# A change to a kernel

A Trainium2 kernel in raw Bass. Each change is traced through the code before it is run; then its result is given, and at the end why.

## The inputs

The reference program's inputs, by name, type and shape:

~~~text
x: float32 [2, 1024, 256]
cond_1024: float32 [2, 256]
L0_cond_w_q: float32 [256, 256]
L0_cond_b_q: float32 [256]
L0_cond_w_k: float32 [256, 256]
L0_cond_b_k: float32 [256]
L0_cond_w_v: float32 [256, 256]
L0_cond_b_v: float32 [256]
L0_cond_w_o: float32 [256, 256]
L0_cond_b_o: float32 [256]
L0_cond_w_f1: float32 [256, 1024]
L0_cond_b_f1: float32 [1024]
L0_cond_w_f2: float32 [1024, 256]
L0_cond_b_f2: float32 [256]
L0_cond_w_ada: float32 [256, 1536]
L0_cond_b_ada: float32 [1536]
~~~

## The kernel

This version passes the check below. Parts that the changes do not touch are left out, as marked.

~~~python
import math
from contextlib import ExitStack
import numpy as np
import concourse.bass as bass
from concourse import mybir
F32 = mybir.dt.float32
F16 = mybir.dt.float16
I32 = mybir.dt.int32
ALU = mybir.AluOpType
ACT = mybir.ActivationFunctionType
AX_X = mybir.AxisListType.X
P = 128
B, S, D, H, FF = 2, 1024, 256, 16, 1024
HD = D // H
KD = D // P
KF = FF // P
TILES = B * S // P
TB = TILES // B
CH = 2
# ... lines 20 to 26 left out
UT = QW // P
LAYER_UNITS = TILES // UT
EPS = 1e-7
EPS2 = EPS * EPS
MAX_TANH = float(np.float32(1.0 - 1e-5))
A = math.atanh(MAX_TANH)
# ... lines 33 to 35 left out
assert C * C > H and A * A / math.sqrt(HD) < 60
SH1, SC1, G1, SH2, SC2, G2 = range(6)
def _atanh_series():
    w = (0.5 - 0.5 * np.cos(np.pi * (np.arange(2000) + 0.5) / 2000)) / 9
    fit = np.polynomial.chebyshev.Chebyshev.fit(w, np.arctanh(np.sqrt(w)) / np.sqrt(w), 4)
    return [float(c) for c in fit.convert(kind=np.polynomial.Polynomial).coef]
ATANH = _atanh_series()
def group(g):
    n = H // HG
# ... lines 45 to 48 left out
ORDER = key_tile_order()
LAST = [ORDER.index((g, KT - 1)) for g in range(GROUPS)]
STAGES = [(g, *part) for part in ((0, 4), (4, 6), (6, KT)) for g in range(2)] + \
    [(g, 0, KT) for g in range(2, GROUPS)]
def timeline():
    fill = {}
# ... lines 55 to 61 stand in the diff
    out += [("uT", 1), ("za", 1), ("zv", 1), ("zb", 1), ("foldF", 0), ("qkT", 0), ("qkT", 1)]
    out += [("split", 1), ("parts", 1), ("foldF", 1), ("foldB", 0)]
    out += [("uT", 2), ("za", 2), ("zv", 2), ("zb", 2), ("qkT", 2), ("qkT", 3)]
    out += [("stage", 0), ("stage", 1), ("sums_zero", 0)]
    put(0, ("split", 2))
    put(4, ("parts", 2))
    put(6, ("uT", 3))
    put(7, ("za", 3))
    put(8, ("zv", 3))
    put(9, ("zb", 3))
    put(10, ("qkT", 4))
    put(11, ("qkT", 5), ("stage", 2), ("stage", 3))
    put(12, ("split", 3))
    put(14, ("parts", 3))
    put(21, ("qkT", 6))
# ... lines 77 to 82 stand in the diff
        put(n + QKT_STEPS[0], ("qkT", 2 * c))
        put(n + QKT_STEPS[1], ("qkT", 2 * c + 1))
    def layers(v, n, d):
        for kind, later in LAYER_STEPS:
            m = {"oT": 2, "y": 2, "u2T": 2, "ff": UT}.get(kind, 1)
            for i in range(m):
                put(n + (later + i * (2 if kind == "ff" else 1)) * d, (kind, m * v + i))
    for v, n in enumerate(LAYERS_AT):
        layers(v, n, LAYERS_PACE)
    layers(LAYER_UNITS - 1, UNITS + 8, 1)
    for n in range(UNITS):
        out.append(("exp", n))
        if n % KTU == KTU - 1 and n >= 2 * KTU - 1:
            out.append(("sums", n // KTU - 1))
        for g in range(GROUPS):
            if n == KTU * LAST[g] + 5:
                out.append(("acc", g))
# ... lines 100 to 109 left out
PROJ_STEPS = (("u", 0), ("u_sq", 2), ("uT", 4), ("za", 6), ("zv", 8), ("zb", 9), ("split", 11), ("parts", 14))
QKT_STEPS = (20, 22)
LAYER_STEPS = (("oT", 0), ("y", 2), ("gy", 4), ("mid", 7), ("mid_tanh", 9), ("x1", 10), ("x1_norm", 14),
               ("x1_rstd", 18), ("u2", 21), ("u2_norm", 24), ("u2T", 24), ("ff", 26), ("end", 33), ("end_y", 36),
               ("end_norm", 39), ("end_tanh", 42))
LAYERS_AT = (74, 138, 202)
LAYERS_PACE = 1.2
TIMELINE = timeline()
SCORES, SUMS = 2, 6
def bank_of(kind, n):
    early = n < 2 if kind == "zb" else n < 4
    return {
        "ada": lambda: SUMS + 1 if n == 0 else SCORES + n - 1, "uT": lambda: 0, "za": lambda: 1, "zv": lambda: 0,
        "zb": lambda: SUMS + 1 if early else 1, "foldT": lambda: SUMS, "foldF": lambda: SUMS,
        "foldB": lambda: SUMS, "qT": lambda: SCORES + 2 * (n % 2) if early else 0,
# ... lines 125 to 130 stand in the diff
        keys = {"qkT": ("kT", "qT")}.get(kind, (kind,))
        if kind in ("ada", "uT", "za", "zv", "zb", "foldT", "foldF", "foldB", "qkT", "accT", "oT", "y", "u2T", "ff"):
            for key in keys:
                bank = bank_of(key, n)
                at[key, n] = (bank, count[bank])
                count[bank] += 1
    return at, count
BANK_USE, BANK_USES = uses_of_banks()
def build(nc, x, cond_t, w_ada, b_ada, w_qkv, b_qkv, w_o, b_o, w_f1, b_f1, b_f1_cols, w_f2, b_f2, out):
    with ExitStack() as ctx:
        def sb(name, shape, dt=F32):
            return ctx.enter_context(nc.sbuf_tensor(name, shape, dt))
        def sem(name):
            return ctx.enter_context(nc.semaphore(name))
        x_sb = sb("x_sb", [P, TILES, D])
        qT = sb("qT", [P, B, H // 2, S], F16)
        kT = sb("kT", [P, B, H // 2, S], F16)
        kz = sb("kz", [P, 2, HG, S], F16)
        v1 = sb("v1", [P, TILES, H, HD + 1])
        probs = sb("probs", [P, RING, HG, QW])
        attn0 = sb("attn0", [P, TB, D])
        accT = sb("accT", [P, QW])
        wo_sb = sb("wo_sb", [P, KD, D])
        fg = sb("fg", [P, KD, 2 * D])
        fg_row = sb("fg_row", [P, 2 * D])
        wqkv_sb = sb("wqkv_sb", [P, KD, 3 * D])
        bqkv_sb = sb("bqkv_sb", [P, 3 * D])
        bo_sb = sb("bo_sb", [P, D])
        b2_sb = sb("b2_sb", [P, D])
        mods = sb("mods", [P, B, 6, D])
        identf = sb("identf", [P, P])
# ... lines 162 to 168 stand in the diff
        sq = proj[:, 2560:4096].rearrange("p (t n) -> p t n", t=CH)
        q_parts = proj[:, 2560:3584].bitcast(F16).rearrange("p (h s e) -> p h s e", s=4, e=HD)
        k_parts = proj[:, 3584:4608].bitcast(F16).rearrange("p (h s e) -> p h s e", s=4, e=HD)
        q_used = qT[:].bitcast(F32)[:, 0, :, 0:D]
        y_sb, x1 = q_used[:, 0:UT], q_used[:, UT:2 * UT]
        u2 = lay[:, 0]
        tT = lay[:, 1].rearrange("p t (k m) -> p t k m", k=KD)
        gz = lay[:, 1]
# ... lines 177 to 181 left out
        u_batch = k_later[:, 0:TB * D].rearrange("p (t d) -> p t d", d=D)
        bada_sb = k_later[:, TB * D:TB * D + 6 * D]
        w1_sb = attn0[:].rearrange("p t d -> p (t d)").rearrange("p (k n) -> p k n", k=KD)
        attn1 = kT[:, 0].rearrange("p h s -> p (h s)").bitcast(F32)[:, 0:TB * D].rearrange("p (t d) -> p t d", d=D)
        attn = [attn0[:], attn1]
        dump = mods[:, 0, SH1:SC1 + 1]
        def u_of(c):
            return u_batch[:, CH * c:CH * (c + 1)] if CH * c < TB else u_two
        at = [0]
        def cols(n):
            at[0] += n
            return small[:, at[0] - n:at[0]]
        stats = cols(2 * TILES).rearrange("p (t s) -> p t s", s=2)
        x_n2, x_rstd, b1_n2 = cols(TILES), cols(TILES), cols(1)
        cols(1)
        cond_sb = cols(KD * B).rearrange("p (k b) -> p k b", k=KD)
        b1c_sb = cols(KF)
        bn = cols(6 * TB).rearrange("p (t s) -> p t s", s=6)
        rowt = [cols(TB) for _ in range(11)]
        usq, ru, clip_t = cols(TB), cols(TB), cols(TB)
        W3 = CH * 3 * (H + 1)
        ss, rn, split_t = cols(W3), cols(W3), cols(W3)
        rden = cols(UT * HG).rearrange("p (t h) -> p t h", h=HG)
# ... lines 205 to 211 stand in the diff
        acc_ps = ctx.enter_context(nc.psum_tensor("acc_ps", [P, 2, QW], F32))
        banks = [wk_ps[:, 0], wk_ps[:, 1], sc_ps[:, 0, 0], sc_ps[:, 0, 1], sc_ps[:, 1, 0], sc_ps[:, 1, 1],
                 acc_ps[:, 0], acc_ps[:, 1]]
        ld_x = [sem(f"ld_x{i}") for i in range(4)]
        ld_cond, ld_bada = sem("ld_cond"), sem("ld_bada")
        ld_ada = [sem(f"ld_ada{i}") for i in range(3)]
        ld_qkv, ld_bqkv, ld_o, ld_bo = sem("ld_qkv"), sem("ld_bqkv"), sem("ld_o"), sem("ld_bo")
        ld_f1, ld_f2, ld_b1, ld_b1c, ld_b2 = sem("ld_f1"), sem("ld_f2"), sem("ld_b1"), sem("ld_b1c"), sem("ld_b2")
        consts = sem("consts")
        bank_full = [sem(f"bank{i}_full") for i in range(8)]
        bank_free = [sem(f"bank{i}_free") for i in range(8)]
        u_ready = sem("u_ready")
        usq_ready = sem("usq_ready")
        zsq_ready = sem("zsq_ready")
        parts_ready = sem("parts_ready")
        kz_ready = [sem(f"kz{i}_ready") for i in range(6)]
        values_ready = sem("values_ready")
        sums_zeroed = sem("sums_zeroed")
        scores_ready = sem("scores_ready")
        probs_ready = sem("probs_ready")
        sums_done = sem("sums_done")
        acc_ready = sem("acc_ready")
        gy_ready = sem("gy_ready")
        ysq_ready = sem("ysq_ready")
        u2_ready, u2sq_ready = sem("u2_ready"), sem("u2sq_ready")
# ... lines 237 to 242 stand in the diff
            bank, use = BANK_USE[key, n]
            eng.wait_ge(bank_full[bank], use + 1)
            return banks[bank], bank_free[bank]
        def drained(eng, key, n):
            bank, use = BANK_USE[key, n]
# ... lines 248 to 253 stand in the diff
            for i in range(2):
                sp.dma_start(x_sb[:, 4 * i:4 * i + 4], x[:, 4 * i:4 * i + 4]).then_inc(ld_x[i], 16)
            for i in range(3):
                sp.dma_start(ada_sb[:, :, 512 * i:512 * (i + 1)], w_ada[:, :, 512 * i:512 * (i + 1)]
                             ).then_inc(ld_ada[i], 16)
# ... lines 259 to 261 left out
            for i in range(2, 4):
                sp.dma_start(x_sb[:, 4 * i:4 * i + 4], x[:, 4 * i:4 * i + 4]).then_inc(ld_x[i], 16)
            sp.dma_start(wo_sb[:], w_o).then_inc(ld_o, 16)
            for kind, n in TIMELINE:
                if kind == "stage":
                    g, t0, t1 = STAGES[n]
                    b, _, hg = group(g)
# ... lines 269 to 272 left out
                    for t in range(t0, t1):
                        drained(sp, "kT", TB * b + t)
                    for odd in range(2):
                        rows = slice(64 * odd, 64 * odd + 64)
                        sp.dma_start(kz[rows, g % 2, odd::2, P * t0:P * t1],
                                     kT[rows, b, 2 * hg:2 * hg + 2, P * t0:P * t1]).then_inc(kz_sem(n), 16)
                elif kind == "end_tanh":
                    sp.wait_ge(out_ready, n + 1)
                    sp.dma_start(out[:, UT * n:UT * (n + 1)], u2).then_inc(stored, 16)
            sp.wait_ge(stored, 16 * LAYER_UNITS)
        @block.gpsimd
        def _(pool):
            n = 0
            for t in (identf, ident):
                pool.memset(t[:], 0.0).then_inc(pool_chain, 1)
                n += 1
                pool.wait_ge(pool_chain, n)
                pool.affine_select(out=t[:], in_=t[:], compare_op=ALU.not_equal, fill=1.0, base=0,
# ... lines 291 to 296 stand in the diff
            act.dma_start(bqkv_sb[:], b_qkv.partition_broadcast(P)).then_inc(ld_bqkv, 16)
            act.dma_start(b1c_sb, b_f1_cols).then_inc(ld_b1c, 16)
            act.dma_start(b1_sb, b_f1.partition_broadcast(P)).then_inc(ld_b1, 16)
            act.dma_start(bo_sb[:], b_o.partition_broadcast(P)).then_inc(ld_bo, 16)
            act.dma_start(b2_sb[:], b_f2.partition_broadcast(P)).then_inc(ld_b2, 16)
            def square(a, junk, total):
                return act.activation(junk, a, ACT.Square, accum_out=total)
            def copy(o, key, n):
# ... lines 305 to 307 left out
                if len(o.shape) == 3:
                    bank = bank.rearrange("p (h m) -> p h m", m=o.shape[2])
                act.activation(o, bank, ACT.Copy).then_inc(freed, 1)
            chain = 0
            tanhs = 0
            for kind, n in TIMELINE:
                if kind == "u_all":
                    for t in range(TB):
                        act.wait_ge(u_ready, t + 1)
                        square(u_batch[:, t], lay[:, t // UT, t % UT], usq[:, t:t + 1]).then_inc(usq_ready, 1)
                elif kind == "u_sq":
                    act.wait_ge(u_ready, CH * (n + 1))
                    for t in range(CH):
                        square(u_two[:, t], sq[:, 0, D * t:D * (t + 1)], usq[:, t:t + 1]).then_inc(usq_ready, 1)
# ... lines 322 to 327 left out
                elif kind == "foldB":
                    copy(fg_row[:], kind, n)
                    act.wait_ge(ld_b1, 16)
                    square(b1_sb, b1_sb, b1_n2).then_inc(b1sq_ready, 1)
                elif kind == "split":
                    for t in range(CH):
                        drained(act, ("zv", "zb")[t], n)
                        act.activation(sq[:, t], z[:, t], ACT.Square).then_inc(zsq_ready, 1)
                elif kind == "qkT" and n < TB:
                    copy(kT[:, 0, :, P * n:P * (n + 1)], "kT", n)
                    copy(qT[:, 0, :, P * n:P * (n + 1)], "qT", n)
                elif kind == "exp":
# ... lines 340 to 343 left out
                    act.activation(probs[:, kt % RING, 2 * (n % 2):2 * (n % 2) + 2], sc_ps[:, n % 2],
                                   ACT.Exp, scale=1.0 / math.sqrt(HD)).then_inc(probs_ready, 1)
                elif kind == "mid":
                    act.wait_ge(gy_ready, 2 * n + 1)
                    if n:
                        act.wait_ge(stored, 16 * n)
                    for i, (a, total) in enumerate(((y_sb, s1), (x1, s2))):
                        for t in range(UT):
                            last = square(a[:, t], (u2, gz)[i][:, t], total[:, t:t + 1])
                    last.then_inc(ysq_ready, 1)
# ... lines 354 to 360 stand in the diff
                    for i, (a, total) in enumerate(((y_sb, s1), (gz, s2))):
                        for t in range(UT):
                            if i:
                                act.wait_ge(act_chain, chain - UT + 1 + t)
                            last = square(a[:, t], u2[:, t], total[:, t:t + 1])
                            if not i:
                                last.then_inc(act_chain, 1)
                                chain += 1
                    last.then_inc(ysq_ready, 1)
                elif kind in ("mid_tanh", "end_tanh"):
                    tanhs += 1
                    act.wait_ge(norm_ready, tanhs)
                    act.activation(tanh_out, tanh_in, ACT.Tanh).then_inc(tanh_ready, 1)
        @block.tensor
        def _(pe):
# ... lines 376 to 391 left out
            for kind, n in TIMELINE:
# ... lines 393 to 419 left out
                elif kind == "uT":
                    bank, filled = take(kind, n)
                    pe.wait_ge(u_ready, CH * (n + 1))
                    if n == 0:
                        pe.wait_ge(consts, 4)
                    turn(bank, [u_of(n)[:, t] for t in range(CH)]).then_inc(filled, 1)
                elif kind == "za":
                    if n == 0:
                        pe.wait_ge(ld_qkv, 16)
                    drained(pe, "uT", n)
# ... lines 430 to 440 left out
                elif kind == "qkT":
                    pe.wait_ge(parts_ready, n // CH + 1)
# ... lines 443 to 464 left out
                elif kind == "sums":
                    g, kt = ORDER[n]
                    b, _, hg = group(g)
# ... lines 468 to 472 left out
                    if g in (0, GROUPS // 2) and kt % CH == 0:
                        pe.wait_ge(values_ready, (TB * b + kt) // CH + 1)
# ... lines 475 to 485 left out
                elif kind == "oT":
                    drained(pe, "accT", (H // HG) * (n // 2 + 1) - 1)
                    bank, filled = take(kind, n)
                    turn(bank, [attn[2 * n // TB][:, (2 * n + t) % TB] for t in range(2)]).then_inc(filled, 1)
                elif kind == "y":
                    if n == 0:
                        pe.wait_ge(ld_o, 16)
                    drained(pe, "oT", n)
# ... lines 494 to 498 left out
                elif kind == "u2T":
                    pe.wait_ge(u2_ready, n // 2 + 1)
                    bank, filled = take(kind, n)
                    turn(bank, [u2[:, 2 * (n % 2) + t] for t in range(2)]).then_inc(filled, 1)
                elif kind == "ff":
                    if n == 0:
                        drained(pe, "foldB", 0)
                    drained(pe, "u2T", n // 2)
                    bank, filled = take(kind, n)
# ... lines 508 to 543 stand in the diff
                link(dve.reciprocal(q, om))
                link(stt(q, n, 1.0, q, ALU.add, ALU.mult))
                link(ts(e2.bitcast(I32), q.bitcast(I32), 0x7F800000, ALU.bitwise_and))
                mark(ts(p1, e2, 1.0, ALU.add))
                mark(ts(m1, e2, -1.0, ALU.mult, 1.0, ALU.add))
                link(ts(q.bitcast(I32), e2.bitcast(I32), 23, ALU.logical_shift_right))
                mark(tt(num, n, p1, ALU.mult))
                mark(tt(den, n, m1, ALU.mult))
                link(ts(q, q.bitcast(I32), 127.0, ALU.subtract, math.log(2.0) / 2, ALU.mult))
                mark(tt(num, num, m1, ALU.add))
                link(tt(den, den, p1, ALU.add))
                link(dve.reciprocal(den, den))
                link(tt(num, num, den, ALU.mult))
                link(tt(den, num, num, ALU.mult))
                link(ts(om, den, ATANH[-1], ALU.mult))
# ... lines 559 to 565 stand in the diff
                link(tt(t1, mean, mean, ALU.mult))
# ... lines 567 to 594 stand in the diff
                    if t < w:
                        first.append(mark(stt(o(t), rows(t), st(t), scale, ALU.subtract, ALU.mult)))
                    if t:
                        after(first[t - 1])
                        row = stt(o(t - 1), o(t - 1), rstd(t - 1), shift, ALU.mult, ALU.add)
                        if each or t == w:
# ... lines 601 to 629 stand in the diff
            dve.wait_ge(ld_bada, 16)
            for part in (SC1, SC2):
                mark(ts(bada_sb[:, D * part:D * (part + 1)], bada_sb[:, D * part:D * (part + 1)], 1.0, ALU.add))
            for i in range(2):
# ... lines 634 to 642 stand in the diff
                       bada_sb[:, 512 * (n % 3):512 * (n % 3 + 1)], ALU.add).then_inc(freed, 1)
                elif kind == "x_stats":
                    for i in range(2 * n, 2 * n + 2):
                        dve.wait_ge(ld_x[i], 16)
# ... lines 647 to 668 stand in the diff
                elif kind in ("za", "zv", "zb"):
                    if n == 0:
                        dve.wait_ge(ld_bqkv, 16)
                    t0 = CH * n if CH * n < TB else 0
                    bank, freed = full(dve, kind, n)
# ... lines 674 to 679 stand in the diff
                        mark(stt(z[:, 0, 2 * D:], bank[:, 0:D], ru[:, t0:t0 + 1], bqkv_sb[:, 2 * D:],
                                 ALU.mult, ALU.add))
                        stt(z[:, 1, 2 * D:], bank[:, D:2 * D], ru[:, t0 + 1:t0 + 2], bqkv_sb[:, 2 * D:],
                            ALU.mult, ALU.add).then_inc(freed, 1)
                    else:
                        stt(z[:, 1, 0:2 * D], bank, ru[:, t0 + 1:t0 + 2], bqkv_sb[:, 0:2 * D],
                            ALU.mult, ALU.add).then_inc(freed, 1)
                elif kind == "split":
                    if n:
                        dve.wait_ge(values_ready, n)
                    nh = CH * 3 * H
                    for t in range(CH):
                        dve.wait_ge(zsq_ready, CH * n + t + 1)
                        link(dve.tensor_reduce(ss[:, 3 * H * t:3 * H * (t + 1)],
# ... lines 694 to 705 stand in the diff
                                  f[:, t, 0:2 * H].unsqueeze(2).to_broadcast([P, 2 * H, HD]), ALU.mult))
                          for t in range(CH)]
                    his = []
                    for t in range(CH):
                        after(qk[t])
                        for s, parts in ((0, q_parts), (1, k_parts)):
                            his.append(mark(dve.tensor_copy(
                                parts[:, H * t:H * (t + 1), 0],
                                z[:, t, D * s:D * (s + 1)].rearrange("p (h e) -> p h e", e=HD))))
                    los = []
                    for t in range(CH):
                        for s, parts, lo in ((0, q_parts, 2), (1, k_parts, 1)):
                            after(his[2 * t + s])
                            los.append(mark(tt(parts[:, H * t:H * (t + 1), lo],
                                               z[:, t, D * s:D * (s + 1)].rearrange("p (h e) -> p h e", e=HD),
                                               parts[:, H * t:H * (t + 1), 0], ALU.subtract)))
                    mark(dve.tensor_copy(q_parts[:, :, 1], q_parts[:, :, 0]))
# ... lines 723 to 733 stand in the diff
                        dve.tensor_copy(dst[:, 1, :, P * (n - TB):P * (n - TB + 1)],
                                        bank.bitcast(F16).rearrange("p (h m) -> p h m", m=P)).then_inc(freed, 1)
                elif kind == "sums_zero":
                    for i in range(SUMS, 8):
                        dve.wait_ge(bank_free[i], BANK_USES[i])
# ... lines 739 to 744 left out
                elif kind == "accT":
# ... lines 746 to 748 left out
                    link(dve.reciprocal(rden, rows[:, :, :, HD]))
                    o = attn[b][:, UT * qh:UT * (qh + 1), HG * HD * hg:HG * HD * (hg + 1)]
                    tt(o.rearrange("p t (h e) -> p t h e", e=HD), rows[:, :, :, 0:HD],
                       rden.unsqueeze(3).to_broadcast([P, UT, HG, HD]), ALU.mult).then_inc(freed, 1)
# ... lines 753 to 756 left out
                elif kind == "y":
                    if n == 0:
                        dve.wait_ge(ld_bo, 16)
                    bank, freed = full(dve, kind, n)
                    mark(stt(y_sb[:, 2 * (n % 2)], bank[:, 0:D], 1.0 / C, bo_sb[:], ALU.mult, ALU.add))
                    stt(y_sb[:, 2 * (n % 2) + 1], bank[:, D:], 1.0 / C, bo_sb[:], ALU.mult, ALU.add).then_inc(freed, 1)
                elif kind == "gy":
                    drained(dve, "y", 2 * n + 1)
# ... lines 765 to 780 stand in the diff
                        xa[t] = mark(stt(x1[:, t], x1[:, t], b_[:, t:t + 1], y_sb[:, t], ALU.mult, ALU.add))
                    after(xa[-1])
# ... lines 783 to 824 stand in the diff
                    for t in range(UT):
                        after(rows[t])
                        rows[t] = mark(stt(y_sb[:, t], y_sb[:, t], r2[:, t:t + 1], gz[:, t], ALU.mult, ALU.add))
# ... lines 828 to 842 stand in the diff
                        after(xa[t])
                        last = stt(u2[:, t], gz[:, t], b_[:, t:t + 1], y_sb[:, t], ALU.mult, ALU.add)
# ... lines 845 to 850 stand in the diff
    import concourse.bacc as bacc
    from concourse.bass_utils import run_bass_kernel_spmd
    def rows(w):
        w = np.asarray(w)
        return np.ascontiguousarray(w.reshape(-1, P, w.shape[-1]).transpose(1, 0, 2))
# ... lines 856 to 858 left out
    arrays = {
        "in_x": rows(np.asarray(x).reshape(B * S, D)),
# ... lines 861 to 877 left out
~~~

## The check

Each version is built for the chip and then run in the instruction-level simulator with its race detector on. The run must end, and the outputs must be finite and agree with the reference within bounds. A version can fail by a data race, a semaphore race, a deadlock, NaN or inf, wrong values, a read of memory that it has not written, or a refusal by the build. The simulator fills memory that was never written with NaN and refuses most reads of bytes that still belong to an earlier tile.

## Change 1, to the kernel above

~~~diff
--- before.py
+++ after.py
@@ -55,7 +55,7 @@
     def put(unit, *jobs):
         for job in jobs:
             fill.setdefault(int(unit), []).append(job)
-    out = [("ada", 0), ("ada_add", 0)] + [("ada", i) for i in range(1, 6)] + [("u_all", 0)]
+    out = [("ada", 0), ("ada_add", 0)] + [("ada", i) for i in range(1, 6)] + [("x_rstd", 0), ("u_all", 0)]
     out += [("uT", 0), ("za", 0), ("zv", 0), ("zb", 0)] + [("ada_add", i) for i in range(1, 6)]
     out += [("split", 0), ("parts", 0)]
     out += [("foldT", i) for i in range(4)]
@@ -77,6 +77,7 @@
     put(22, ("qkT", 7), ("stage", 4), ("stage", 5))
     put(23, ("x_stats", 1))
     put(25, ("x_norm", 1))
+    put(29, ("x_rstd", 1))
     for c, n in zip(range(TB // CH, TILES // CH), PROJ_AT):
         for kind, later in PROJ_STEPS:
             put(n + later, (kind, c))
@@ -125,6 +126,7 @@
         "kT": lambda: SCORES + 1 + 2 * (n % 2) if early else 1, "accT": lambda: n % 2,
         "oT": lambda: n % 2, "y": lambda: n % 2, "u2T": lambda: n % 2, "ff": lambda: n % 2,
     }[kind]()
+TOKEN_STEPS = ("x_rstd", "u_all", "u_sq", "x1_rstd", "mid", "mid_tanh", "u2_norm", "end", "end_norm", "end_tanh")
 def uses_of_banks():
     at, count = {}, [0] * 8
     for kind, n in TIMELINE:
@@ -162,7 +164,7 @@
         ident = sb("ident", [P, P], F16)
         proj = sb("proj", [P, 4608])
         lay = sb("lay", [P, 2, UT, D])
-        small = sb("small", [P, 664])
+        small = sb("small", [P, 696])
         u_two = proj[:, 0:512].rearrange("p (t d) -> p t d", t=CH)
         uT = proj[:, 512:1024].rearrange("p (t k m) -> p t k m", t=CH, k=KD)
         z = proj[:, 1024:2560].rearrange("p (t n) -> p t n", t=CH)
@@ -205,7 +207,7 @@
         s12, rs12, ts12 = cols(2 * UT), cols(2 * UT), cols(2 * UT)
         s1, s2, r_, r_s2 = s12[:, 0:UT], s12[:, UT:], rs12[:, 0:UT], rs12[:, UT:]
         s3, n_, al, y2, p_, a_, b_, t_, n2_1, rstd1, r2, usq2, d1, d2, r1 = (cols(UT) for _ in range(15))
-        tanh_in, tanh_out = cols(UT), cols(UT)
+        tanh_in, tanh_out, clip2_t = cols(UT), cols(UT), cols(UT)
         st1 = cols(2 * UT).rearrange("p (t s) -> p t s", s=2)
         wk_ps = ctx.enter_context(nc.psum_tensor("wk_ps", [P, 2, 512], F32))
         sc_ps = ctx.enter_context(nc.psum_tensor("sc_ps", [P, 2, 2, QW], F32))
@@ -237,6 +239,13 @@
         norm_ready, tanh_ready = sem("norm_ready"), sem("tanh_ready")
         out_ready, stored = sem("out_ready"), sem("stored")
         b1sq_ready = sem("b1sq_ready")
+        logs_ready = sem("logs_ready")
+        rstd_ready = sem("rstd_ready")
+        ru_ready = sem("ru_ready")
+        heads_ready = sem("heads_ready")
+        dots_ready = sem("dots_ready")
+        ab_ready = sem("ab_ready")
+        r2_ready, r1_ready = sem("r2_ready"), sem("r1_ready")
         dve_chain, pool_chain, act_chain = sem("dve_chain"), sem("pool_chain"), sem("act_chain")
         block = ctx.enter_context(nc.Block())
         def full(eng, key, n):
@@ -248,6 +257,79 @@
             eng.wait_ge(bank_free[bank], use + 1)
         def kz_sem(stage):
             return kz_ready[stage if stage < 6 else STAGES[stage][0] % 2]
+        def on_pool(kind, n):
+            return (kind in ("x_rstd", "u_sq") and n > 0
+                    or kind in TOKEN_STEPS and kind not in ("x_rstd", "u_all", "u_sq") and n < LAYER_UNITS - 1)
+        def token_step(work, kind, n):
+            eng, mark, link, ts, mul, add = work.eng, work.mark, work.link, work.ts, work.mul, work.add
+            def mobius_norm():
+                link(ts(s12, s12, EPS2, ALU.max))
+                work.rsqrt(rs12, s12, ts12)
+                mark(ts(r_, r_, A, ALU.mult, 1.0, ALU.min))
+                link(mul(n_, s2, r_s2))
+                mul(tanh_in, n_, r_).then_inc(norm_ready, 1)
+            def mobius_factors(x2, tanhs):
+                mark(ts(b_, x2, -1.0, ALU.mult, 1.0, ALU.add))
+                mark(ts(p_, s3, 2.0, ALU.mult))
+                eng.wait_ge(tanh_ready, tanhs)
+                link(mul(al, tanh_out, r_s2))
+                mark(mul(y2, al, al))
+                mark(mul(p_, p_, al))
+                link(mul(b_, b_, al))
+                mark(mul(y2, y2, s2))
+                link(ts(p_, p_, 1.0, ALU.add))
+                mark(add(a_, p_, y2))
+                link(mul(t_, x2, y2))
+                link(add(t_, t_, p_))
+                ts(t_, t_, EPS, ALU.max).then_inc(ab_ready, 1)
+            if kind in ("x_rstd", "x1_rstd"):
+                eng.wait_ge(logs_ready, n + 1 if kind == "x_rstd" else B + n + 1)
+                st, rstd = ((stats[:, TB * n:TB * (n + 1)], x_rstd[:, TB * n:TB * (n + 1)]) if kind == "x_rstd"
+                            else (st1, rstd1))
+                w = st.shape[1]
+                t2, s = rowt[1][:, 0:w], rowt[3][:, 0:w]
+                t1, t0 = rowt[0][:, 0:w], rowt[2][:, 0:w]
+                link(mul(s, s, t2))
+                link(mul(t1, s, s))
+                link(mul(t1, t1, st[:, :, 1]))
+                link(ts(t1, t1, 1e-6, ALU.add))
+                work.rsqrt(t2, t1, t0)
+                mul(rstd, s, t2).then_inc(rstd_ready, 1)
+            elif kind in ("u_all", "u_sq"):
+                w = TB if kind == "u_all" else CH
+                eng.wait_ge(usq_ready, TB if kind == "u_all" else CH * (n + 1))
+                if kind == "u_sq":
+                    drained(eng, "zb", n - 1)
+                work.clip(ru[:, 0:w], usq[:, 0:w], clip_t[:, 0:w]).then_inc(ru_ready, 1)
+            elif kind == "mid":
+                eng.wait_ge(ysq_ready, 2 * n + 1)
+                mobius_norm()
+            elif kind == "mid_tanh":
+                eng.wait_ge(dots_ready, 3 * n + 1)
+                mobius_factors(x_n2[:, UT * n:UT * (n + 1)], 2 * n + 1)
+            elif kind == "u2_norm":
+                eng.wait_ge(u2sq_ready, n + 1)
+                work.clip(r2, usq2, clip2_t).then_inc(r2_ready, 1)
+            elif kind == "end":
+                eng.wait_ge(r2_ready, n + 1)
+                eng.wait_ge(dots_ready, 3 * n + 2)
+                drained(eng, "ff", UT * n + UT - 1)
+                mark(mul(d2, d2, r2))
+                link(mul(clip2_t, r2, r2))
+                link(mul(d1, d1, clip2_t))
+                mark(ts(d2, d2, 2.0, ALU.mult))
+                link(add(d1, d1, d2))
+                if n == 0:
+                    eng.wait_ge(b1sq_ready, 1)
+                link(ts(d1, d1, b1_n2, ALU.add))
+                link(work.clip(r1, d1, clip2_t))
+                mul(r2, r1, r2).then_inc(r1_ready, 1)
+            elif kind == "end_norm":
+                eng.wait_ge(ysq_ready, 2 * n + 2)
+                mobius_norm()
+            elif kind == "end_tanh":
+                eng.wait_ge(dots_ready, 3 * n + 3)
+                mobius_factors(n2_1, 2 * n + 2)
         @block.sync
         def _(sp):
             sp.dma_start(cond_sb, cond_t).then_inc(ld_cond, 16)
@@ -291,6 +373,20 @@
                                    pattern=[[-1, P]], channel_multiplier=1).then_inc(consts, 1)
             pool.memset(v1[:, :, :, HD:HD + 1], 1.0).then_inc(consts, 1)
             pool.memset(kz[:].bitcast(F32), 0.0).then_inc(consts, 1)
+            work = Work(pool, pool_chain, pool=True)
+            work.count = n
+            for kind, n in TIMELINE:
+                if on_pool(kind, n):
+                    token_step(work, kind, n)
+                elif kind == "parts":
+                    pool.wait_ge(heads_ready, n + 1)
+                    f = ss[:, 0:CH * 3 * H].rearrange("p (t h) -> p t h", t=CH)
+                    values = [work.tt(v1[:, CH * n + t, :, 0:HD],
+                                      z[:, t, 2 * D:3 * D].rearrange("p (h e) -> p h e", e=HD),
+                                      f[:, t, 2 * H:3 * H].unsqueeze(2).to_broadcast([P, H, HD]), ALU.mult)
+                              for t in range(CH)]
+                    work.mark(values[0])
+                    values[1].then_inc(values_ready, 1)
         @block.scalar
         def _(act):
             act.dma_start(bada_sb, b_ada.partition_broadcast(P)).then_inc(ld_bada, 16)
@@ -354,7 +450,7 @@
                 elif kind == "u2_norm":
                     act.wait_ge(u2_ready, n + 1)
                     for t in range(UT):
-                        last = square(u2[:, t], gz[:, t], usq2[:, t:t + 1])
+                        last = square(u2[:, t], y_sb[:, t], usq2[:, t:t + 1])
                     last.then_inc(u2sq_ready, 1)
                 elif kind == "end_norm":
                     act.wait_ge(gy_ready, 2 * n + 2)
@@ -508,36 +604,20 @@
                     product(bank, lambda k: tT[:, n % UT, k], lambda k: fg[:, k]).then_inc(filled, 1)
         @block.vector
         def _(dve):
-            count = [0]
-            def mark(ins):
-                count[0] += 1
-                ins.then_inc(dve_chain, 1)
-                return count[0]
-            def after(n):
-                dve.wait_ge(dve_chain, n)
-            def link(ins):
-                after(mark(ins))
-            def tt(o, a, b, op):
-                return dve.tensor_tensor(o, a, b, op)
-            def ts(o, a, s1, op1, s2=None, op2=None):
-                if op2 is None:
-                    return dve.tensor_scalar(o, a, s1, None, op1)
-                return dve.tensor_scalar(o, a, s1, s2, op1, op2)
-            def stt(o, a, s, b, op1, op2):
-                return dve.scalar_tensor_tensor(o, a, s, b, op1, op2)
-            dumps = [0, 0]
-            def dot(a, b, o):
-                if dumps[-2]:
-                    after(dumps[-2])
-                ins = dve.tensor_tensor_reduce(dump[:, len(dumps) % 2], a, b, 1.0, 0.0, ALU.mult, ALU.add, o)
-                dumps.append(mark(ins))
-                return dumps[-1]
-            def rsqrt(y, a, t):
-                link(ts(y.bitcast(I32), a.bitcast(I32), -0.5, ALU.mult, float(0x5F3759DF), ALU.add))
-                for _ in range(3):
-                    link(tt(t, y, y, ALU.mult))
-                    link(stt(t, t, -0.5, a, ALU.mult, ALU.mult))
-                    link(stt(y, t, 1.5, y, ALU.add, ALU.mult))
+            work = Work(dve, dve_chain)
+            mark, after, link, tt, ts, stt = work.mark, work.after, work.link, work.tt, work.ts, work.stt
+            def dots(a, b, o, uses):
+                if uses > 1:
+                    dve.wait_ge(dots_ready, uses - 1)
+                done = []
+                for t in range(UT):
+                    if t >= 2:
+                        after(done[t - 2])
+                    ins = dve.tensor_tensor_reduce(dump[:, t % 2], a(t), b(t), 1.0, 0.0, ALU.mult, ALU.add,
+                                                   o[:, t:t + 1])
+                    if t < UT - 1:
+                        done.append(mark(ins))
+                ins.then_inc(dots_ready, 1)
             def atanh(o, n, w):
                 om, q, e2, p1, m1, num, den = (t[:, 0:w] for t in rowt[4:11])
                 link(ts(om, n, -1.0, ALU.mult, 1.0, ALU.add))
@@ -559,7 +639,7 @@
                 for c in ATANH[-2:0:-1]:
                     link(stt(om, om, c, den, ALU.add, ALU.mult))
                 link(stt(om, om, ATANH[0], num, ALU.add, ALU.mult))
-                link(tt(o, om, q, ALU.add))
+                return tt(o, om, q, ALU.add)
             def row_norm(st, n2, w):
                 t1, t2, n, s = (t[:, 0:w] for t in rowt[0:4])
                 mean, var = st[:, :, 0], st[:, :, 1]
@@ -567,28 +647,16 @@
                 link(tt(t1, t1, var, ALU.add))
                 mark(ts(n2, t1, float(D), ALU.mult))
                 link(ts(t1, t1, float(D), ALU.mult, EPS2, ALU.max))
-                rsqrt(t2, t1, n)
+                work.rsqrt(t2, t1, n)
                 link(tt(n, t1, t2, ALU.mult))
                 link(ts(n, n, MAX_TANH, ALU.min))
-                atanh(s, n, w)
-            def row_rstd(st, rstd, w):
-                t1, t2, n, s = (t[:, 0:w] for t in rowt[0:4])
-                link(tt(s, s, t2, ALU.mult))
-                link(tt(t1, s, s, ALU.mult))
-                link(tt(t1, t1, st[:, :, 1], ALU.mult))
-                link(ts(t1, t1, 1e-6, ALU.add))
-                rsqrt(t2, t1, n)
-                link(tt(rstd, s, t2, ALU.mult))
+                atanh(s, n, w).then_inc(logs_ready, 1)
             def row_stats(st, rows, w):
                 last = [mark(dve.bn_stats(bn[:, t], rows[:, t])) for t in range(w)]
                 for t in range(w):
                     after(last[t])
                     last[t] = mark(dve.bn_aggr(st[:, t], bn[:, t]))
                 after(last[-1])
-            def clip(r, n2, t):
-                link(ts(n2, n2, EPS2, ALU.max))
-                rsqrt(r, n2, t)
-                link(ts(r, r, A, ALU.mult, 1.0, ALU.min))
             def modulate(o, rows, st, rstd, scale, shift, w, u_sem, each):
                 first = []
                 for t in range(w + 1):
@@ -601,29 +669,8 @@
                             row.then_inc(u_sem, 1)
                         else:
                             mark(row)
-            def mobius_norm():
-                link(ts(s12, s12, EPS2, ALU.max))
-                rsqrt(rs12, s12, ts12)
-                mark(ts(r_, r_, A, ALU.mult, 1.0, ALU.min))
-                link(tt(n_, s2, r_s2, ALU.mult))
-                link(tt(n_, n_, r_, ALU.mult))
-                ts(tanh_in, n_, EPS, ALU.max).then_inc(norm_ready, 1)
-            def mobius_factors(x2, tanhs):
-                dve.wait_ge(norm_ready, tanhs)
-                mark(ts(b_, x2, -1.0, ALU.mult, 1.0, ALU.add))
-                link(dve.reciprocal(n_, tanh_in))
-                link(tt(n_, n_, r_, ALU.mult))
-                dve.wait_ge(tanh_ready, tanhs)
-                link(tt(al, tanh_out, n_, ALU.mult))
-                mark(tt(y2, al, al, ALU.mult))
-                mark(stt(p_, s3, 2.0, al, ALU.mult, ALU.mult))
-                link(tt(b_, b_, al, ALU.mult))
-                mark(tt(y2, y2, s2, ALU.mult))
-                link(ts(p_, p_, 1.0, ALU.add))
-                mark(tt(a_, p_, y2, ALU.add))
-                link(tt(t_, x2, y2, ALU.mult))
-                link(tt(t_, t_, p_, ALU.add))
-                link(ts(t_, t_, EPS, ALU.max))
+            def mobius_ab(uses):
+                dve.wait_ge(ab_ready, uses)
                 link(dve.reciprocal(t_, t_))
                 mark(tt(a_, a_, t_, ALU.mult))
                 link(tt(b_, b_, t_, ALU.mult))
@@ -634,9 +681,9 @@
                 dve.wait_ge(ld_x[i], 16)
             row_stats(stats[:, 0:TB], x_sb[:, 0:TB], TB)
             row_norm(stats[:, 0:TB], x_n2[:, 0:TB], TB)
-            row_rstd(stats[:, 0:TB], x_rstd[:, 0:TB], TB)
-            tanhs = 0
             for kind, n in TIMELINE:
+                if kind in TOKEN_STEPS and not on_pool(kind, n) and kind not in ("u_all", "end_tanh"):
+                    token_step(work, kind, n)
                 if kind == "ada_add":
                     bank, freed = full(dve, "ada", n)
                     tt(mods[:, n // 3, 2 * (n % 3):2 * (n % 3) + 2].rearrange("p m d -> p (m d)"), bank,
@@ -647,22 +694,19 @@
                     row_stats(stats[:, TB * n:TB * (n + 1)], x_sb[:, TB * n:TB * (n + 1)], TB)
                 elif kind == "x_norm":
                     row_norm(stats[:, TB * n:TB * (n + 1)], x_n2[:, TB * n:TB * (n + 1)], TB)
-                    row_rstd(stats[:, TB * n:TB * (n + 1)], x_rstd[:, TB * n:TB * (n + 1)], TB)
                 elif kind in ("u_all", "u"):
                     w, dst = (TB, u_batch) if kind == "u_all" else (CH, u_two)
                     t0 = 0 if kind == "u_all" else CH * n
                     b = t0 // TB
                     if kind == "u_all":
                         drained(dve, "ada", 0)
+                    if n in (0, TB // CH):
+                        dve.wait_ge(rstd_ready, b + 1)
                     modulate(lambda t: dst[:, t], lambda t: x_sb[:, t0 + t], lambda t: stats[:, t0 + t, 0:1],
                              lambda t: x_rstd[:, t0 + t:t0 + t + 1], mods[:, b, SC1], mods[:, b, SH1], w,
                              u_ready, True)
                     if kind == "u_all":
-                        dve.wait_ge(usq_ready, TB)
-                        clip(ru, usq, clip_t)
-                elif kind == "u_sq":
-                    dve.wait_ge(usq_ready, CH * (n + 1))
-                    clip(ru[:, 0:CH], usq[:, 0:CH], clip_t[:, 0:CH])
+                        token_step(work, kind, n)
                 elif kind == "uT" and CH * n >= TB:
                     bank, freed = full(dve, kind, n)
                     dve.tensor_copy(uT.rearrange("p t k m -> p (t k m)"), bank).then_inc(freed, 1)
@@ -674,6 +718,7 @@
                     if kind == "za":
                         if n:
                             dve.wait_ge(values_ready, n)
+                        dve.wait_ge(ru_ready, max(1, n - TB // CH + 2))
                         stt(z[:, 0, 0:2 * D], bank, ru[:, t0:t0 + 1], bqkv_sb[:, 0:2 * D],
                             ALU.mult, ALU.add).then_inc(freed, 1)
                     elif kind == "zv":
@@ -694,12 +739,14 @@
                                                sq[:, t].rearrange("p (h e) -> p h e", e=HD), AX_X, ALU.add))
                     link(dve.tensor_reduce(ss[:, nh:], ss[:, 0:nh].rearrange("p (s h) -> p s h", h=H), AX_X, ALU.add))
                     link(ts(ss, ss, EPS2, ALU.max))
-                    rsqrt(rn, ss, split_t)
+                    work.rsqrt(rn, ss, split_t)
                     link(ts(rn[:, nh:], rn[:, nh:], C * A, ALU.mult, C, ALU.min))
-                    link(stt(ss[:, 0:nh].rearrange("p (s h) -> p s h", h=H),
-                             rn[:, 0:nh].rearrange("p (s h) -> p s h", h=H), A,
-                             rn[:, nh:].unsqueeze(2).to_broadcast([P, CH * 3, H]), ALU.mult, ALU.min))
+                    stt(ss[:, 0:nh].rearrange("p (s h) -> p s h", h=H),
+                        rn[:, 0:nh].rearrange("p (s h) -> p s h", h=H), A,
+                        rn[:, nh:].unsqueeze(2).to_broadcast([P, CH * 3, H]), ALU.mult, ALU.min
+                        ).then_inc(heads_ready, 1)
                 elif kind == "parts":
+                    dve.wait_ge(heads_ready, n + 1)
                     f = ss[:, 0:CH * 3 * H].rearrange("p (t h) -> p t h", t=CH)
                     qk = [mark(tt(z[:, t, 0:2 * D].rearrange("p (h e) -> p h e", e=HD),
                                   z[:, t, 0:2 * D].rearrange("p (h e) -> p h e", e=HD),
@@ -723,11 +770,6 @@
                     after(los[-1])
                     mark(dve.tensor_copy(q_parts[:, :, 3], q_parts[:, :, 2]))
                     dve.tensor_copy(k_parts[:, :, 2:4], k_parts[:, :, 0:2]).then_inc(parts_ready, 1)
-                    values = [tt(v1[:, CH * n + t, :, 0:HD], z[:, t, 2 * D:3 * D].rearrange("p (h e) -> p h e", e=HD),
-                                 f[:, t, 2 * H:3 * H].unsqueeze(2).to_broadcast([P, H, HD]), ALU.mult)
-                              for t in range(CH)]
-                    mark(values[0])
-                    values[1].then_inc(values_ready, 1)
                 elif kind == "qkT" and n >= TB:
                     for key, dst in (("kT", kT), ("qT", qT)):
                         bank, freed = full(dve, key, n)
@@ -765,16 +807,9 @@
                     b = UT * n // TB
                     tt(x1, y_sb, mods[:, b, G1].unsqueeze(1).to_broadcast([P, UT, D]), ALU.mult).then_inc(gy_ready, 1)
                     dve.wait_ge(gy_ready, 2 * n + 1)
-                    for t in range(UT):
-                        last = dot(x1[:, t], x_sb[:, UT * n + t], s3[:, t:t + 1])
-                    after(last)
-                elif kind == "mid":
-                    dve.wait_ge(ysq_ready, 2 * n + 1)
-                    mobius_norm()
-                elif kind == "mid_tanh":
-                    tanhs += 1
-                    mobius_factors(x_n2[:, UT * n:UT * (n + 1)], tanhs)
+                    dots(lambda t: x1[:, t], lambda t: x_sb[:, UT * n + t], s3, 3 * n + 1)
                 elif kind == "x1":
+                    mobius_ab(2 * n + 1)
                     xa = [mark(ts(y_sb[:, t], x_sb[:, UT * n + t], a_[:, t:t + 1], ALU.mult)) for t in range(UT)]
                     for t in range(UT):
                         after(xa[t])
@@ -783,42 +818,31 @@
                     row_stats(st1, x1, UT)
                 elif kind == "x1_norm":
                     row_norm(st1, n2_1, UT)
-                elif kind == "x1_rstd":
-                    row_rstd(st1, rstd1, UT)
                 elif kind == "u2":
                     b = UT * n // TB
                     if n:
                         dve.wait_ge(stored, 16 * n)
+                    dve.wait_ge(rstd_ready, B + n + 1)
                     modulate(lambda t: u2[:, t], lambda t: x1[:, t], lambda t: st1[:, t, 0:1],
                              lambda t: rstd1[:, t:t + 1], mods[:, b, SC2], mods[:, b, SH2], UT,
                              u2_ready, False)
                     dve.wait_ge(u2_ready, n + 1)
-                    for t in range(UT):
-                        dot(u2[:, t], fg_row[:, D:2 * D], d2[:, t:t + 1])
-                elif kind == "u2_norm":
-                    dve.wait_ge(u2sq_ready, n + 1)
-                    clip(r2, usq2, t_)
+                    dots(lambda t: u2[:, t], lambda t: fg_row[:, D:2 * D], d2, 3 * n + 2)
                 elif kind == "ff":
                     bank, freed = full(dve, kind, n)
                     t = n % UT
+                    if not t:
+                        dve.wait_ge(u2sq_ready, n // UT + 1)
                     mark(dve.tensor_copy(y_sb[:, t], bank[:, 0:D]))
-                    after(dumps[-1])
+                    dve.wait_ge(dots_ready, 3 * (n // UT) + 2)
                     dve.tensor_tensor_reduce(dump[:, 0], u2[:, t], bank[:, D:2 * D], 1.0, 0.0, ALU.mult, ALU.add,
                                              d1[:, t:t + 1]).then_inc(freed, 1)
                     drained(dve, kind, n)
-                elif kind == "end":
-                    mark(tt(d2, d2, r2, ALU.mult))
-                    link(tt(t_, r2, r2, ALU.mult))
-                    link(tt(d1, d1, t_, ALU.mult))
-                    link(stt(d1, d2, 2.0, d1, ALU.mult, ALU.add))
-                    if n == 0:
-                        dve.wait_ge(b1sq_ready, 1)
-                        dve.wait_ge(ld_b2, 16)
-                    link(ts(d1, d1, b1_n2, ALU.add))
-                    clip(r1, d1, t_)
-                    link(tt(r2, r1, r2, ALU.mult))
                 elif kind == "end_y":
                     b = UT * n // TB
+                    dve.wait_ge(r1_ready, n + 1)
+                    if n == 0:
+                        dve.wait_ge(ld_b2, 16)
                     rows = []
                     for t in range(UT):
                         rows.append(mark(stt(gz[:, t], fg_row[:, 0:D], r1[:, t:t + 1], b2_sb[:], ALU.mult, ALU.add)))
@@ -828,15 +852,11 @@
                     after(rows[-1])
                     tt(gz, y_sb, mods[:, b, G2].unsqueeze(1).to_broadcast([P, UT, D]), ALU.mult).then_inc(gy_ready, 1)
                     dve.wait_ge(gy_ready, 2 * n + 2)
-                    for t in range(UT):
-                        last = dot(gz[:, t], x1[:, t], s3[:, t:t + 1])
-                    after(last)
-                elif kind == "end_norm":
-                    dve.wait_ge(ysq_ready, 2 * n + 2)
-                    mobius_norm()
+                    dots(lambda t: gz[:, t], lambda t: x1[:, t], s3, 3 * n + 3)
                 elif kind == "end_tanh":
-                    tanhs += 1
-                    mobius_factors(n2_1, tanhs)
+                    if not on_pool(kind, n):
+                        token_step(work, kind, n)
+                    mobius_ab(2 * n + 2)
                     xa = [mark(stt(y_sb[:, t], x1[:, t], a_[:, t:t + 1], x_sb[:, UT * n + t], ALU.mult, ALU.add))
                           for t in range(UT)]
                     for t in range(UT):
@@ -845,6 +865,44 @@
                         if t < UT - 1:
                             mark(last)
                     last.then_inc(out_ready, 1)
+class Work:
+    def __init__(self, eng, chain, pool=False):
+        self.eng, self.chain, self.pool, self.count = eng, chain, pool, 0
+    def mark(self, ins):
+        self.count += 1
+        ins.then_inc(self.chain, 1)
+        return self.count
+    def after(self, n):
+        self.eng.wait_ge(self.chain, n)
+    def link(self, ins):
+        self.after(self.mark(ins))
+    def tt(self, o, a, b, op):
+        return self.eng.tensor_tensor(o, a, b, op)
+    def ts(self, o, a, s1, op1, s2=None, op2=None):
+        if op2 is None:
+            return self.eng.tensor_scalar(o, a, s1, None, op1)
+        return self.eng.tensor_scalar(o, a, s1, s2, op1, op2)
+    def stt(self, o, a, s, b, op1, op2):
+        return self.eng.scalar_tensor_tensor(o, a, s, b, op1, op2)
+    def mul(self, o, a, b):
+        return self.tt(o, a, b, ALU.mult)
+    def add(self, o, a, b):
+        return self.tt(o, a, b, ALU.add)
+    def rsqrt(self, y, a, t):
+        self.link(self.ts(y.bitcast(I32), a.bitcast(I32), -0.5, ALU.mult, float(0x5F3759DF), ALU.add))
+        for _ in range(3):
+            self.link(self.mul(t, y, y))
+            if self.pool:
+                self.link(self.mul(t, t, a))
+                self.link(self.ts(t, t, -0.5, ALU.mult, 1.5, ALU.add))
+                self.link(self.mul(y, y, t))
+            else:
+                self.link(self.stt(t, t, -0.5, a, ALU.mult, ALU.mult))
+                self.link(self.stt(y, t, 1.5, y, ALU.add, ALU.mult))
+    def clip(self, r, n2, t):
+        self.link(self.ts(n2, n2, EPS2, ALU.max))
+        self.rsqrt(r, n2, t)
+        return self.ts(r, r, A, ALU.mult, 1.0, ALU.min)
 def kernel(x, cond_1024, L0_cond_w_q, L0_cond_b_q, L0_cond_w_k, L0_cond_b_k, L0_cond_w_v, L0_cond_b_v,
            L0_cond_w_o, L0_cond_b_o, L0_cond_w_f1, L0_cond_b_f1, L0_cond_w_f2, L0_cond_b_f2,
            L0_cond_w_ada, L0_cond_b_ada):
~~~

### Trace

1. The hunks, in order.
- TIMELINE gains ("x_rstd", 0) before u_all, and ("x_rstd", 1) at unit 29.
- TOKEN_STEPS is a new tuple.
- `small` grows from 664 to 696 columns, and `clip2_t` (UT columns) is added.
- New semaphores: logs, rstd, ru, heads, dots, ab, r2 and r1.
- `on_pool` and `token_step` are new: x_rstd, u clip, mobius_norm, mobius_factors, u2 clip and end, run on Pool or VectorE.
- Pool gains a TIMELINE loop with the v1 product for "parts".
- The ACT u2_norm junk output moves from gz to y_sb.
- VectorE: helpers move to `Work`, `dot` becomes `dots`, and row_norm ends on logs_ready. The row_rstd, clip and mobius bodies leave.
- VectorE gains waits in u, za, parts, x1, u2, ff, end_y and end_tanh.
- Class `Work` is added, with a Pool form of rsqrt.

2. Sizes. TB = 8. With UT = 4 and HG = 4 (the lines defining HG and QW are left out; QW = 512 fits the 2 KiB banks), the columns are 66 + 4 + 8 + 48 + 88 + 24 + 306 + 16 + 24 + 60 + 12 + 8 = 664. That fits 696, so there is no overrun. The growth is 128 bytes per partition.

3. Engine legality. Every Pool operand (stats, rowt, usq, ru, s12, d1, d2, z, ss, v1) is SBUF. The PSUM reads in ff, za and y stay on VectorE. The Trainium skill's PSUM page bars GpSimd from PSUM, and nothing here breaks that. Pool's rsqrt avoids scalar_tensor_tensor. `work.count = n` is 2, matching the two pool_chain increments of the identity memsets.

4. x_rstd and rowt. Does Pool read rowt[1] and rowt[3] while VectorE rewrites them? logs_ready is 1 before the loop, 2 after x_norm 1, and B+n+1 = 3+n after x1_norm n, which are the values token_step waits for. VectorE reaches x1_norm 0 only after "u" 4 waited `rstd_ready, b + 1` = 2. x1_norm n+1 comes after u2 n waited for B+n+1. The temporaries are safe. rstd_ready takes increments from both engines (VectorE for x_rstd 0 and the last unit), and each value is waited for before the next can be produced.

5. ru and usq. u_all brings ru_ready to 1; u_sq 4 waits usq_ready 10 and `drained(eng, "zb", n - 1)` with n = 4, then gives 2. za 4 waits max(1, 2) = 2, and za 0..3 wait 1. ru is overwritten only after zb n-1 consumed it.

6. v1 on Pool. Split n ends on heads_ready n+1; Pool then reads z columns 512..767 and ss. VectorE's parts writes only z columns 0..511, so the two touch disjoint bytes. The next za and split wait `values_ready, n`, which covers Pool's reads of z and ss. values[1] carries values_ready while values[0] only marks pool_chain. Each core does its shares in order, and completion needs all eight, so values[1] done implies values[0] done.

7. mid and mid_tanh on Pool. mobius_norm links s12, rs12 and n_; r_ is marked and covered by the following link. In mobius_factors b_ and p_ are covered by the link on al, y2 and p_ by the link on b_, y2 again by the link on p_, and a_ by the links on t_. DVE waits `ab_ready, uses` with 2n+1 or 2n+2. s3 and s12 are rewritten only by work behind that wait. The algebra agrees: the old al was tanh_out * r_ / (s2 * r_s2 * r_), which is tanh_out * r_s2 for a clamped s2.

8. dots. The count per unit is gy 3n+1, u2 3n+2, end_y 3n+3, one increment each. Within a call, `after(done[t - 2])` guards the two dump slots. Across calls `dots_ready, uses - 1` does. ff waits 3n+2 before dump slot 0. These counts are consistent.

9. u2_norm junk in y_sb. ACT writes y_sb after u2_ready n+1, when VectorE has already used y_sb in x1. VectorE's ff then waits `u2sq_ready, n // UT + 1` before its first write to y_sb. The move closes.

10. `end`, operation by operation. Entry waits: r2_ready n+1, dots_ready 3n+2, and ff drained to 4n+3. Then:
`mark(mul(d2, d2, r2))` followed by `link(mul(clip2_t, r2, r2))`, whose wait covers both.
`link(mul(d1, d1, clip2_t))` waits for d1.
`mark(ts(d2, d2, 2.0, ALU.mult))` writes d2 and waits for nothing.
`link(add(d1, d1, d2))` reads d2 as the very next instruction.
Does any wait fall between the last two? `mark` only increments the chain; `link` issues its instruction first and waits afterwards. So the wait inside `link(add…)` comes after the add has been issued, and the write of d2 is unordered with the add's read.

11. Could engine order excuse it? For n = 0..2 this runs on Pool. There the skill's warning concerns partitions written by a different core, and d2 is read in the same partitions, so silicon might be right. For n = 3, `n < LAYER_UNITS - 1` is false, and the same lines run on VectorE. The Trainium skill's vector page says that the pipeline drain does not make a same-engine read-after-write safe and that it needs a semaphore. d2 is four columns wide, all within the tail that can be read stale. The removed line `link(stt(d1, d2, 2.0, d1, ALU.mult, ALU.add))` read d2 after the links covering it; splitting it in two made a new dependent pair without the wait.

12. Is an unwaited dependent pair normal in this kernel? In atanh, `mark(tt(num, n, p1…))` follows a link that covers p1; x1 uses `after(xa[t])`; modulate uses `after(first[t - 1])`. Every printed read-after-write pair elsewhere on Pool or VectorE has a wait. This one stands alone.

13. Remaining places. In the rest of `end`, `link(work.clip(r1, …))` precedes `mul(r2, r1, r2)`, and end_y waits `r1_ready, n + 1`. b1_n2 is guarded by b1sq_ready, and b2_sb's wait moved to end_y. As for deadlock, Pool follows TIMELINE order, and each wait traced on it is met by earlier timeline work or work independent of Pool's later steps. Even if "u" 4 preceded x_rstd 1, that step depends only on logs_ready. No cycle appears.

14. Weighing. Space, semaphore counts, slot reuse and algebra hold. The one fault is the write of d2 by `ts(d2, d2, 2.0, …)` against its read in the next `add`. It is in the program on every schedule, on Pool from unit 0 and on VectorE at unit 3. The race detector is expected to report it as an unordered access to SBUF; the residual doubt is whether it models same-engine order this strictly.

Verdict before the run: it fails with a data race (chance of passing: 10 in 100).

### Result

The version failed with a data race.

~~~text
RaceCondition: Single-core race (core 0)
READ(small) without proper synchronization with prior op WRITE(small) which is Pool instruction #169, but this READ is only synchronized with Pool instructions through #168.
Prior Instruction I-577 :  PL TensorScalarPtr wait:S[pool_chain]>=143 out=[dt.float32@small_set+636:[[696, 128], [1, 4]]] in=[dt.float32@small_set+636:[[696, 128], [1, 4]], 2] op0=AluOpType.mult reverse0=False op1=AluOpType.bypass reverse1=False apply_transpose=False is_tensor_scalar_addr=False is_scalar_tensor_tensor=False is_tensor_tensor_scan=False negate_second_output=False  update:S[pool_chain]++1
Current Instruction I-578 :  PL TensorTensor out=[dt.float32@small_set+632:[[696, 128], [1, 4]]] in=[dt.float32@small_set+632:[[696, 128], [1, 4]], dt.float32@small_set+636:[[696, 128], [1, 4]]] op=AluOpType.add  update:S[pool_chain]++1
~~~

## Trying a fix

Step 10 found it. Pool instruction #169, `I-577`, is `mark(ts(d2, d2, 2.0, ALU.mult))` writing `small` column 636; `I-578` is the add reading 636, synchronized only through #168. The repair needs a wait between them, on Pool and VectorE alike.

~~~diff
--- before.py
+++ after.py
@@ -318,5 +318,5 @@
                 link(mul(clip2_t, r2, r2))
                 link(mul(d1, d1, clip2_t))
-                mark(ts(d2, d2, 2.0, ALU.mult))
+                link(ts(d2, d2, 2.0, ALU.mult))
                 link(add(d1, d1, d2))
                 if n == 0:
~~~

`link` waits for the count of the doubling itself before the add is issued, on whichever engine runs `end`. The chain is incremented exactly as often as before, so no later count moves, and no space is added. The other marked writes in `token_step` are each covered by a later link before their reader. The remaining risk is a handoff between Pool and VectorE in units 0 to 3 that the first race hid, or one resting on lines left out. Chance of passing: 88 in 100.

The patched version passed the check.

The run confirms that the race is gone and that no second fault stood behind it in the simulator; the patched version was not run on a chip. The patch cures the fault on Pool and VectorE and keeps the whole change. It gives up only the overlap of the doubling with the add, which the data forbids. The older `link(mul(d1, d1, clip2_t))` still makes the doubling wait for a product it does not read. No other printed place needs mending.

## Why change 1 failed

The deciding rule, from the message, is that program order on Pool does not order a compute instruction's read after an earlier one's write. Before the change the doubling sat inside `link(stt(d1, d2, 2.0, d1, ALU.mult, ALU.add))`, so no doubled d2 was ever stored, and the link on d1 before it covered d2.

On Pool the same core serves the same partitions in both instructions, so the run in the simulator does not show that a chip would go wrong there. Unit 3 runs these lines on VectorE, where the Trainium skill's vector page reports stale reads between consecutive dependent instructions without a semaphore, so a chip is exposed there (not run).

The trace in hindsight. Step 10 decided the case, and step 11 rightly separated Pool in units 0 to 2 from VectorE in unit 3.

The 664 columns of step 2 recount correctly, and the message's offsets and four-column operands fit that layout. Its UT and HG, the left-out PROJ_AT behind the order in steps 4 and 13, and "This one stands alone" in step 12 rest partly on unprinted lines. Step 7's form of the old `al` leaves out the removed floor `ts(tanh_in, n_, EPS, ALU.max)`: the old and new forms agree only where `s2 * r_s2 * r_` is at least `EPS`. The aside in step 13 is incomplete: VectorE itself raises logs_ready to 2 in x_norm 1, so "u" 4 must still follow x_norm 1 for its wait on rstd_ready to be met.

The result settles step 14's doubt: the detector does demand a wait or an explicit drain between two such dependent Pool instructions. The patched version supports the closures of steps 2 to 9 and 13 in the simulator only.

To carry over. When a fused `scalar_tensor_tensor` is split into two instructions, check that a wait on the new intermediate stands before the instruction that reads it; a `link` waits only after issuing its own instruction.
